# A change to a kernel

A Trainium2 kernel in raw Bass for eight cores. Each change is traced through the code before it is run; then its result is given, and at the end why.

## The inputs

From the reference program:

~~~python
kernel_name = 'mk_prb_d1_jaxref_1024_3732dc'
def setup_inputs(seed: int = 0):
    np.random.seed(seed)
    _w = jnp.asarray
    def _L0_attn_setup():
        import jax, jax.numpy as jnp
        import numpy as np
        B, T, D, H = (4, 2048, 1024, 16)
        HD = D // H
        def l2_norm(x, eps=1e-12):
            return x / jnp.maximum(jnp.linalg.norm(x, axis=-1, keepdims=True), eps)
        key = jax.random.key(seed)
        ks = jax.random.split(key, 11)
        std = 0.02
        w = lambda k, shape: jax.random.normal(k, shape, jnp.float32) * std
        return dict(x=jax.random.normal(ks[0], (B, T, D), jnp.float32), Wq=w(ks[1], (D, D)), Wk=w(ks[2], (D, D)), Wv=w(ks[3], (D, D)), Wgamma=w(ks[4], (D, H)), Wf1=w(ks[5], (D, HD)), Wf2=w(ks[6], (HD, D)), Wog1=w(ks[7], (D, HD)), Wog2=w(ks[8], (HD, D)), norm_w=jnp.ones((D,), jnp.float32), Wo=w(ks[9], (D, D)))
    _L0_attn_in = _L0_attn_setup()
    def _L0_ffn_setup():
        import jax, jax.numpy as jnp
        import numpy as np
        D_IN, D_HID = (1024, 4096)
        def _ternary(key, shape):
            return jax.random.randint(key, shape, -1, 2).astype(jnp.float32)
        def _tlin(x, w, s):
            return jnp.einsum('bsi,oi->bso', x, w) * s
        key = jax.random.key(seed)
        ks = jax.random.split(key, 12)
        inv = lambda fan: 1.0 / np.sqrt(fan).astype(np.float32)
        return {'x': jax.random.normal(ks[0], (4, 2048, D_IN), dtype=jnp.float32), 'w1_w': _ternary(ks[1], (D_HID, D_IN)), 'w1_s': jax.random.uniform(ks[2], (D_HID,), dtype=jnp.float32) * inv(D_IN), 'w2_w': _ternary(ks[3], (D_HID, D_IN)), 'w2_s': jax.random.uniform(ks[4], (D_HID,), dtype=jnp.float32) * inv(D_IN), 'h1_w': _ternary(ks[5], (D_HID, D_HID)), 'h1_s': jax.random.uniform(ks[6], (D_HID,), dtype=jnp.float32) * inv(D_HID), 'h2_w': _ternary(ks[7], (D_HID, D_HID)), 'h2_s': jax.random.uniform(ks[8], (D_HID,), dtype=jnp.float32) * inv(D_HID), 'w3_w': _ternary(ks[9], (D_IN, D_HID)), 'w3_s': jax.random.uniform(ks[10], (D_IN,), dtype=jnp.float32) * inv(D_HID)}
    _L0_ffn_in = _L0_ffn_setup()
    _d = {
        "L0_attn_x": _L0_attn_in["x"],
        "L0_attn_Wq": _L0_attn_in["Wq"],
        "L0_attn_Wk": _L0_attn_in["Wk"],
        "L0_attn_Wv": _L0_attn_in["Wv"],
        "L0_attn_Wgamma": _L0_attn_in["Wgamma"],
        "L0_attn_Wf1": _L0_attn_in["Wf1"],
        "L0_attn_Wf2": _L0_attn_in["Wf2"],
        "L0_attn_Wog1": _L0_attn_in["Wog1"],
        "L0_attn_Wog2": _L0_attn_in["Wog2"],
        "L0_attn_norm_w": _L0_attn_in["norm_w"],
        "L0_attn_Wo": _L0_attn_in["Wo"],
        "L0_ffn_w1_w": _L0_ffn_in["w1_w"],
        "L0_ffn_w1_s": _L0_ffn_in["w1_s"],
        "L0_ffn_w2_w": _L0_ffn_in["w2_w"],
        "L0_ffn_w2_s": _L0_ffn_in["w2_s"],
        "L0_ffn_h1_w": _L0_ffn_in["h1_w"],
        "L0_ffn_h1_s": _L0_ffn_in["h1_s"],
        "L0_ffn_h2_w": _L0_ffn_in["h2_w"],
        "L0_ffn_h2_s": _L0_ffn_in["h2_s"],
        "L0_ffn_w3_w": _L0_ffn_in["w3_w"],
        "L0_ffn_w3_s": _L0_ffn_in["w3_s"],
    }
    _x0 = _d["L0_attn_x"]
    _d["L0_attn_x"] = jax.random.normal(jax.random.fold_in(jax.random.key(seed), 1), (8, 4096, 1024), dtype=_x0.dtype)
    del _x0
    return _d
~~~

## The kernel

This version passes the check below. Parts that the changes do not touch are left out, as marked.

~~~python
import numpy as np
import ml_dtypes
import concourse.bass as bass
import concourse.mybir as mybir
from concourse.bass_utils import run_bass_kernel_spmd
from contextlib import ExitStack
BF16 = mybir.dt.bfloat16
F32 = mybir.dt.float32
AF = mybir.ActivationFunctionType
ALU = mybir.AluOpType
AX = mybir.AxisListType
BND = ml_dtypes.bfloat16
T, D, NH, HD, CH = 4096, 1024, 16, 64, 64
BT = 1024
NB = T // BT
NT = T // 128
SBK = 16
def _tile_ocp(w):
    din, dout = w.shape
    dc, oc = din // 128, dout // 128
    return np.ascontiguousarray(
        w.reshape(dc, 128, oc, 128).transpose(2, 1, 0, 3).reshape(oc, 128, dc * 128))
def host_prepare(inputs):
# ... lines 24 to 47 left out
    cm["actc"] = np.tile(np.array([[1e-5, 1.0, 4e-5, 0.0]], np.float32), (128, 1))
# ... lines 49 to 59 left out
def declare_io(nc):
    d = {}
    def di(name, shape, dtype, kind="ExternalInput"):
        d[name] = nc.dram_tensor(name, list(shape), dtype, kind=kind).ap()
# ... lines 64 to 70 left out
    di("w12", (16, 128, 4096), F32)
    di("h1t", (32, 128, 4096), F32)
    di("h2t", (32, 128, 4096), F32)
    di("w3t", (8, 128, 4096), F32)
    di("wot", (8, 128, 1024), F32)
    for nm, n in (("s1", 32), ("s2", 32), ("sh1", 32), ("sh2", 32), ("s3", 8), ("nw", 8)):
        di(nm, (128, n), F32)
    di("actc", (128, 4), F32)
    di("mask", (128, 128), BF16)
    di("lcum", (128, 128), BF16)
    di("ident", (128, 128), BF16)
    di("y", (8, 128, T), F32, kind="ExternalOutput")
    for nm in ("hd1", "hd2", "hd3"):
        di(nm, (32, 128, T), BF16, kind="Internal")
    di("pd", (64, 2, 64, 8, 64), BF16, kind="Internal")
    for nm in ("nd", "ed"):
        di(nm, (64, 16, 64, 64), BF16, kind="Internal")
    di("fmd", (NT, 128, 2048), BF16, kind="Internal")
    di("vd", (64, 2, 64, 512), BF16, kind="Internal")
    di("kd", (64, 2, 64, 512), BF16, kind="Internal")
    di("ond", (8, 128, T), BF16, kind="Internal")
    return d
def unit_places():
    pre, place, tail = list(range(16)), {}, []
    n = 16
    for tk in range(NT):
        b = tk // 8
        cnt = ((1, 1, 0, 1, 1, 1, 1), (1, 1, 1, 1, 1, 1, 2), (1, 1, 1, 1, 1, 1, 2), (1, 1, 0, 1, 1, 1, 1))[b]
        for k in range(7):
            place[tk, k] = list(range(n, n + cnt[k]))
            n += cnt[k]
    tail = list(range(n, 256))
    return pre, place, tail
def build_program():
    nc = bass.Bass("TRN2", target_bir_lowering=False)
    io = declare_io(nc)
    stack = ExitStack()
    PRE, PLACE, TAIL = unit_places()
    def unit_ot(nu):
        u = nu % 64
        return (u // 2, u % 2) if nu >= 4 else (u % 2, u // 2)
    def sem(name):
        return stack.enter_context(nc.semaphore("s_" + name))
    def sem2(name):
        return [sem(name + "0"), sem(name + "1")]
    def sem3(name):
        return [sem(name + "0"), sem(name + "1"), sem(name + "2")]
    def sem4(name):
        return [sem(name + "%d" % i) for i in range(4)]
    def sb(name, shape, dtype, st):
        return st.enter_context(nc.sbuf_tensor(name, shape, dtype))
    with stack:
# ... lines 123 to 138 left out
        dn01 = stack.enter_context(nc.psum_tensor("dn01", [128, 1024], F32))
        b23 = stack.enter_context(nc.psum_tensor("b23", [128, 1024], F32))
        b45 = stack.enter_context(nc.psum_tensor("b45", [128, 1024], F32))
        b67 = stack.enter_context(nc.psum_tensor("b67", [128, 1024], F32))
        with ExitStack() as st:
# ... lines 144 to 161 left out
            xn0 = sb("xn0", [128, 8, BT], BF16, st)
            xn = [xn0, sb("xn1", [128, 8, BT], BF16, st)]
            fm = [sb("fm%d" % i, [128, 24, 128], BF16, st) for i in range(2)]
            npt = sb("npt", [128, 2, 2, 8, 64], BF16, st)
# ... lines 166 to 173 left out
        HB = [sb("HB%d" % i, [128, 32 * BT], BF16, stack) for i in range(2)]
        with ExitStack() as st:
            E = sb("E", [128, 4096], F32, st)
            N = sb("N", [128, 4096], BF16, st)
# ... lines 178 to 201 left out
        E_STORES = 8 * SBK
        s_const, s_pw, s_wqkv = sem("const"), sem("pw"), sem3("wqkv")
        s_wl = sem3("wl")
        s_xl, s_bn, s_mv, s_lnr, s_rs, s_xnm, s_xT = (
            sem2("xl"), sem("bn"), sem("mv"), sem("lnr"), sem("rs"), sem("xnm"), sem("xt"))
        s_id, s_xp, s_actc = sem("id"), [sem("xp%d" % i) for i in range(8)], sem("actc")
        s_z, s_zc, s_q, s_qa, s_k, s_ka, s_ksq = (
            sem("z"), sem("zc"), sem("q"), sem("qa"), sem("k"), sem("ka"), sem("ksq"))
        s_ss, s_ssm, s_rl, s_rn, s_kn = sem("ss"), sem("ssm"), sem("rl"), sem("rn"), sem("kn")
        s_gm, s_ga, s_gp, s_v, s_vc, s_vs = (
            sem("gm"), sem("ga"), sem("gp"), sem("v"), sem("vc"), sem2("vs"))
        s_gk, s_abs, s_ez, s_ln1, s_mn, s_gkb = (
            sem("gk"), sem("abs"), sem("ez"), sem("ln1"), sem("mn"), sem("gkb"))
        s_c1, s_gs, s_ep, s_em, s_ea = sem("c1"), sem("gs"), sem("ep"), sem("em"), sem("ea")
        s_kb, s_eg, s_ab, s_pk = sem("kb"), sem("eg"), sem("ab"), sem("pk")
        s_xe, s_pT, s_fk, s_fa, s_fq = sem("xe"), sem("pT"), sem("fk"), sem("fa"), sem("fq")
        s_dr, s_dm, s_dc, s_ks, s_fs = sem("dr"), sem("dm"), sem("dc"), sem2("ks"), sem2("fs")
        s_oT, s_oe = sem("oT"), sem("oe")
        s_ap, s_ape, s_ns = sem("ap"), sem("ape"), sem("ns")
        s_l1a, s_l1b, s_l1t, s_l1h = sem("l1a"), sem("l1b"), sem("l1t"), sem("l1h")
        s_hs, s_hl, s_hm, s_hg = sem3("hs"), sem2("hl"), sem("hm"), sem("hg")
        s_nl, s_inv, s_e16, s_es = sem("nl"), sem("inv"), sem("e16"), sem("es")
# ... lines 224 to 232 left out
        def chunk_place(h):
            c, pos = h // 7, h % 7
            return (c, pos) if c < 64 else (None, pos)
        def pe_unit(e, nu, both=True):
            b, u = nu // 64, nu % 64
# ... lines 238 to 243 left out
            if nu == 0:
                e.wait_ge(s_xe, 4)
            if nu == 2 or (u == 0 and b):
                e.wait_ge(s_xe, 8 * (b + 1))
            if nu >= 2:
                e.wait_ge(s_l1t, nu - 1)
            for dc in range(8):
                mm = e.matmul(dn01[:, bk * 512:bk * 512 + 512], r[:, w + dc * 128:w + dc * 128 + 128],
                              xn[b % 2][:, dc, ts * 512:ts * 512 + 512], start=(dc == 0), stop=(dc == 7))
            mm.then_inc(s_l1a, 1)
            if not both:
                return
            pe_unit_b(e, nu)
        def pe_unit_b(e, nu):
            b, u = nu // 64, nu % 64
            oc, ts = unit_ot(nu)
            bk = nu % 2
            r = ring[nu // 4 % 3]
            if nu >= 2:
                e.wait_ge(s_l1h, nu - 1)
            w = (oc % 2) * 2048 + 1024
            for dc in range(8):
                mm = e.matmul(b23[:, bk * 512:bk * 512 + 512], r[:, w + dc * 128:w + dc * 128 + 128],
                              xn[b % 2][:, dc, ts * 512:ts * 512 + 512], start=(dc == 0), stop=(dc == 7))
            mm.then_inc(s_l1b, 1)
        def pe_proj(e, tk, kind):
            b, c0 = tk // 8, (tk % 8) * 128
            for hf in range(2):
                for dc in range(8):
                    mm = e.matmul(b45[:, hf * 512:hf * 512 + 512], xn[b % 2][:, dc, c0:c0 + 128],
                                  wqkv[:, kind, dc, hf * 512:hf * 512 + 512], start=(dc == 0), stop=(dc == 7))
            return mm
        def pe_xnt(e, j):
            P = b45 if j >= 8 or j % 2 == 0 else b67
            e.wait_ge(s_xnm, j + 1)
            if 2 <= j < 8:
                e.wait_ge(s_xe, j - 1)
            for dc in range(8):
                mm = e.matmul(P[:, dc * 128:dc * 128 + 128], xnt_of(j)[:, dc * 128:dc * 128 + 128], ident[:],
                              start=True, stop=True)
            mm.then_inc(s_xT, 1)
        def pe_pack(e, tk, kind):
            if kind == 0:
# ... lines 287 to 293 left out
            for p in range(8):
                m = kind * 1024 + p * 128
                mm = e.matmul(b67[:, p * 128:p * 128 + 128], pack[tk % 2][:, m:m + 128], ident[:],
                              start=True, stop=True)
            mm.then_inc(s_pT, 1)
        def pe_dec(e):
            e.wait_ge(s_dr, 2 * SBK * NT)
            e.wait_ge(s_ape, 2 * NT)
            for p in range(8):
                mm = e.matmul(b67[:, p * 64:p * 64 + 64], decr[:, p * 128:p * 128 + 128], ident[0:64, 0:64],
                              start=True, stop=True, skip_group_check=True)
            mm.then_inc(s_dm, 1)
        def pe_ap(e, tk, half):
            F = fm[tk % 2]
            for pl in range(4):
                p = half * 4 + pl
                for hp in range(2):
                    r0 = hp * 64
                    o0 = hp * 512 + pl * 128
                    for c in range(2):
                        mm = e.matmul(b67[c * 64:c * 64 + 64, o0:o0 + 128], F[r0:r0 + 64, p, c * 64:c * 64 + 64],
                                      F[r0:r0 + 64, 8 + p:24:8, c * 64:c * 64 + 64],
                                      start=True, stop=True, tile_position=(r0, c * 64), skip_group_check=True)
            mm.then_inc(s_ap, 1)
        def tensor_p1(e):
# ... lines 319 to 328 left out
            for tk in range(NT):
                b, c0 = tk // 8, (tk % 8) * 128
                if tk % 8 == 0:
                    e.wait_ge(s_xe, 8 * (b + 1))
                if tk:
                    e.wait_ge(s_ep, tk)
                    e.wait_ge(s_em, tk)
                    e.wait_ge(s_gs, tk)
                else:
                    e.wait_ge(s_wqkv[0], 8 * SBK)
                pe_proj(e, tk, 0).then_inc(s_q, 1)
                if tk >= 2:
                    e.wait_ge(s_ape, 2 * (tk - 1))
                if tk % 4 == 0:
                    if tk == 0:
                        e.wait_ge(s_pw, 3 * SBK)
                    for dc in range(8):
                        mm = e.matmul(b67[:, 0:512], f1og1[:, dc * 128:dc * 128 + 128],
                                      xn[b % 2][:, dc, c0:c0 + 512], start=(dc == 0), stop=(dc == 7))
                    mm.then_inc(s_z, 1)
                for dc in range(8):
                    mm = e.matmul(b67[:, 512:528], xn[b % 2][:, dc, c0:c0 + 128], wgam[:, dc * 16:dc * 16 + 16],
                                  start=(dc == 0), stop=(dc == 7))
                mm.then_inc(s_gm, 1)
# ... lines 353 to 367 left out
                if tk == 0:
                    e.wait_ge(s_wqkv[2], 8 * SBK)
                pe_proj(e, tk, 2).then_inc(s_v, 1)
                if not PLACE[tk, 2]:
                    pe_unit_b(e, PLACE[tk, 1][0])
# ... lines 373 to 378 left out
                for hf in range(2):
                    mm = e.matmul(b45[:, hf * 512:hf * 512 + 512], zog[0:64, tk * 128:tk * 128 + 128],
                                  f2og2[0:64, hf * 512:hf * 512 + 512], start=True, stop=True)
                mm.then_inc(s_gk, 1)
# ... lines 383 to 397 left out
                if tk + 8 < NT:
                    e.wait_ge(s_xe, tk + 9)
                for hf in range(2):
                    mm = e.matmul(b45[:, hf * 512:hf * 512 + 512], lcum[:], gkb[:, hf * 512:hf * 512 + 512],
                                  start=True, stop=True)
                mm.then_inc(s_c1, 1)
# ... lines 404 to 423 left out
        def pe_half_group(e, Gd, half):
# ... lines 425 to 427 left out
            if half == 0:
# ... lines 429 to 432 left out
                if Gd < 2:
                    e.wait_ge(s_l1t, 256)
                else:
                    e.wait_ge(s_hg, Gd - 1)
            for dc in range(half * 16, half * 16 + 16):
# ... lines 438 to 442 left out
        def tensor_p2(e):
            for Gd in range(256):
                pe_half_group(e, Gd, 0)
                pe_half_group(e, Gd, 1)
        def pe_chain(e, c, pos):
            tk, cp = c // 2, c % 2
            tb = tk % 2
            if pos == 0:
                if cp == 0:
                    e.wait_ge(s_rr[tb], 8 * SBK * (tk // 2 + 1))
                if c == 0:
                    e.wait_ge(s_bi, 1)
                    e.wait_ge(s_l1h, 256)
                else:
                    e.wait_ge(s_g, c)
                    e.wait_ge(s_S, c)
# ... lines 459 to 469 left out
            if pos == 2:
                e.wait_ge(s_B, c + 1)
                if c == 0:
                    e.wait_ge(s_em, NT)
                    e.wait_ge(s_ep, NT)
                else:
                    e.wait_ge(s_U, c)
                for p in range(8):
                    for hp in range(2):
                        r0 = hp * 64
                        mm = e.matmul(b45[r0:r0 + 64, p * 64:p * 64 + 64], er[tb][r0:r0 + 64, cp, p, :],
                                      Bsb[r0:r0 + 64, p * 64:p * 64 + 64],
                                      start=True, stop=True, tile_position=(r0, r0), skip_group_check=True)
                mm.then_inc(s_um, 1)
            if pos == 4:
# ... lines 485 to 487 left out
                for p in range(8):
                    for hp in range(2):
                        r0 = hp * 64
                        o0 = 64 - r0
                        e.matmul(b67[r0:r0 + 64, p * 64:p * 64 + 64], kr[tb][r0:r0 + 64, cp, p * 64:p * 64 + 64],
                                 Usb[r0:r0 + 64, p * 64:p * 64 + 64],
                                 start=True, stop=True, tile_position=(r0, r0), skip_group_check=True)
# ... lines 495 to 500 left out
                for hp in range(2):
                    o0 = 64 - hp * 64
                    mm = e.matmul(b45[o0:o0 + 64, 512:1024], zog[64:128, c * 64:c * 64 + 64],
                                  f2og2[64:128, hp * 512:hp * 512 + 512],
                                  start=True, stop=True, tile_position=(64, o0), skip_group_check=True)
                mm.then_inc(s_og, 1)
        def pe_ot(e, tk, hf):
            if hf == 0:
                e.wait_ge(s_on, tk + 1)
            if tk or hf:
                e.wait_ge(s_oe, 2 * tk + hf)
            for i in range(4):
                m = hf * 512 + i * 128
                mm = e.matmul(b67[:, 512 + i * 128:640 + i * 128], gt[tk % 2][:, m:m + 128], ident[:],
                              start=True, stop=True, skip_group_check=True)
            mm.then_inc(s_oT, 1)
        def turn_place(h):
            t, q = h // 14 - 1, h % 14
            return (t, q - 4) if 0 <= t < NT and q in (4, 5) else (None, None)
        def tensor_p3(e):
            for h in range(512):
                pe_half_group(e, 256 + h // 2, h % 2)
                c, pos = chunk_place(h)
                if c is not None:
                    pe_chain(e, c, pos)
                tk, hf = turn_place(h)
                if tk is not None:
                    pe_ot(e, tk, hf)
        def tensor_p4(e):
# ... lines 530 to 533 left out
            for m in range(32):
                blk, oc = m // 8, m % 8
                slot, n = 320 + m, 8 + blk
                pf, pw = (dn01, b23) if m % 2 == 0 else (b45, b67)
                e.wait_ge(s_wl[slot % 3], SBK * (slot // 3 + 1))
                if oc == 0:
# ... lines 540 to 561 left out
        def xb_of(j):
            if j >= 8:
                return xb[j % 2]
            return (xb[0], xb[1], za, ksq, kn, npt[:].rearrange("p a b c d -> p (a b c d)").bitcast(F32), pack[0][:, 0:2048].bitcast(F32), pack[1][:, 0:2048].bitcast(F32))[j]
        def xnt_of(j):
            return xnt[j % 2] if j >= 6 else (xnt[0], xnt[1], em, ep, ea, gkb)[j]
        def dve_ln_stats(e, j):
            x = xb_of(j)
            if j < 8:
                e.wait_ge(s_xp[j], SBK)
            else:
                e.wait_ge(s_xl[j % 2], SBK * (j // 2 - 3))
            if j:
# ... lines 575 to 581 left out
        def dve_ln_norm(e, j):
            e.wait_ge(s_rs, j + 1)
            e.wait_ge(s_mv, j + 1)
            if j >= 6:
                e.wait_ge(s_xT, j - 5 if j < 8 else j - 1)
            e.tensor_scalar(xnt_of(j)[:], xb_of(j)[:], mv[:, (j % 2) * 2:(j % 2) * 2 + 1],
                            rst[:, j % 2:j % 2 + 1], op0=ALU.subtract, op1=ALU.mult).then_inc(s_xnm, 1)
        def dve_unit(e, nu):
            oc, ts = unit_ot(nu)
            bk, O = nu % 2, (nu // 64) * 32 + oc
            e.wait_ge(s_l1b, nu + 1)
            e.wait_ge(s_l1t, nu + 1)
            if ts == 0 and O >= 3:
                e.wait_ge(s_hs[O % 3], SBK * (O // 3))
            e.scalar_tensor_tensor(hst[O % 3][:, ts * 512:ts * 512 + 512], b23[:, bk * 512:bk * 512 + 512],
                                   s2c[:, oc:oc + 1], tsl[bk][:], op0=ALU.mult, op1=ALU.mult).then_inc(s_l1h, 1)
        def dve_ape(e, tk, half):
            n = 2 * tk + half
            e.wait_ge(s_ap, n + 1)
            if half == 0 and tk:
                e.wait_ge(s_ns, 12 * SBK * tk)
            e.tensor_tensor(npt[:, half].rearrange("p a h t -> p h a t"),
                            b67[:].rearrange("p (h a t) -> p h a t", h=8, a=2),
                            mask[:].rearrange("p (a t) -> p a t", a=2).unsqueeze(1).broadcast_to((128, 8, 2, 64)),
                            op=ALU.mult).then_inc(s_ape, 1)
        def dve_fm(e, tk, kind):
            pb = tk % 2
            e.wait_ge(s_pT, 3 * tk + kind + 1)
            if kind == 2 and tk >= 2:
                e.wait_ge(s_fs[pb], SBK * (tk // 2))
            e.tensor_copy(fm[pb][:, kind * 8:kind * 8 + 8, :].rearrange("p a b -> p (a b)"),
                          b67[:]).then_inc(s_fk if kind == 0 else s_fq, 1)
        def vector_p1(e):
            for j in range(9):
                if j < 8:
                    dve_ln_stats(e, j)
                if j:
                    dve_ln_norm(e, j - 1)
            e.wait_ge(s_const, 8 * SBK)
            for nu in PRE[0:2]:
                dve_unit(e, nu)
            for nu in PRE[2:8]:
                dve_unit(e, nu)
            dve_ln_stats(e, 8)
            for nu in PRE[8:10]:
                dve_unit(e, nu)
            dve_ln_norm(e, 8)
            for nu in PRE[10:]:
                dve_unit(e, nu)
            for tk in range(NT):
# ... lines 632 to 642 left out
                e.wait_ge(s_ss, tk + 1)
                e.tensor_scalar(ss[:], ss[:], 1e-24, None, op0=ALU.max).then_inc(s_ssm, 1)
                if PLACE[tk, 2]:
                    for nu in PLACE[tk, 1]:
                        dve_unit(e, nu)
                e.wait_ge(s_ga, tk + 1)
                if tk:
                    e.wait_ge(s_eg, tk)
                e.tensor_scalar(gp[:], tg[:], -0.5, -0.5, op0=ALU.mult, op1=ALU.add).then_inc(s_gp, 1)
                e.wait_ge(s_v, tk + 1)
                if tk >= 2:
                    e.wait_ge(s_vs[pb], 2 * SBK * (tk // 2))
                e.tensor_copy(vb[pb][:], b45[:]).then_inc(s_vc, 1)
                for nu in PLACE[tk, 2] or PLACE[tk, 1]:
                    dve_unit(e, nu)
                if tk:
                    dve_fm(e, tk - 1, 2)
                e.wait_ge(s_abs, tk + 1)
                if tk:
                    e.wait_ge(s_gkb, tk)
                e.tensor_scalar(mn[:], b45[:], 0.0, None, op0=ALU.min).then_inc(s_mn, 1)
                if tk:
                    dve_ape(e, tk - 1, 0)
                e.wait_ge(s_mn, tk + 1)
                e.wait_ge(s_ln1, tk + 1)
                if tk:
                    e.wait_ge(s_gs, tk)
                    e.wait_ge(s_c1, tk)
                e.tensor_tensor(gkb[:], mn[:], za[:], op=ALU.subtract).then_inc(s_gkb, 1)
                e.wait_ge(s_rn, tk + 1)
                e.wait_ge(s_ka, tk + 1)
                if tk:
                    e.wait_ge(s_ab, tk)
                e.tensor_tensor(h16(kn[:]), h16(kb[pb][:]), rn[:].unsqueeze(-1).broadcast_to((128, 16, 64)),
                                op=ALU.mult).then_inc(s_kn, 1)
                if j < NT:
                    dve_ln_norm(e, j)
                for nu in PLACE[tk, 3] + PLACE[tk, 4]:
                    dve_unit(e, nu)
                if tk:
                    dve_ape(e, tk - 1, 1)
                e.wait_ge(s_c1, tk + 1)
                e.wait_ge(s_gkb, tk + 1)
                e.wait_ge(s_em, tk + 1)
                e.wait_ge(s_ep, tk + 1)
                e.tensor_tensor(za[:], b45[:], gkb[:], op=ALU.add).then_inc(s_gs, 1)
                for nu in PLACE[tk, 5]:
                    dve_unit(e, nu)
# ... lines 691 to 741 left out
        def dve_chain(e, c, pos):
# ... lines 743 to 751 left out
            if pos == 4:
                kd = b67[:, 0:512].rearrange("p (a b) -> p a b", a=8)
                S3 = Sst[:].rearrange("p (a b) -> p a b", a=8)
                e.wait_ge(s_pu, c + 1)
# ... lines 756 to 764 left out
        def dve_gstat(e, tk):
            g = gt[tk % 2]
            e.wait_ge(s_gm2[tk % 2], 4 * SBK * (tk // 2 + 1))
            if tk:
                e.wait_ge(s_gv, tk)
            e.bn_stats(gst[:, 0:6], g[:, 0:512]).then_inc(s_gb, 1)
            e.bn_stats(gst[:, 6:12], g[:, 512:1024]).then_inc(s_gb, 1)
            e.wait_ge(s_gb, 2 * (tk + 1))
            if tk:
                e.wait_ge(s_on, tk)
            e.bn_aggr(gmv[:], gst[:]).then_inc(s_gv, 1)
        def dve_oln(e, tk):
            g = gt[tk % 2]
            e.wait_ge(s_gr, tk + 1)
            e.wait_ge(s_gv, tk + 1)
            e.tensor_scalar(g[:], g[:], gmv[:, 0:1], grs[:, 0:1],
                            op0=ALU.subtract, op1=ALU.mult).then_inc(s_on, 1)
        def vector_p3(e):
            e.wait_ge(s_es, E_STORES)
            e.memset(Sst[:], 0.0).then_inc(s_bi, 1)
            e.wait_ge(s_bi, 1)
            for h in range(452):
                c, pos = chunk_place(h)
                if c is not None:
                    dve_chain(e, c, pos)
                if h == 450:
                    dve_gstat(e, NT - 1)
                if h == 451:
                    dve_oln(e, NT - 1)
        def vector_p4(e):
            e.wait_ge(s_wo, 8 * SBK)
            for oc in range(8):
                w = wo[:, oc, :].rearrange("p (a b) -> p a b", b=128)
                e.tensor_tensor(w, w, nwc[:].unsqueeze(-1).broadcast_to((128, 8, 128)),
                                op=ALU.mult).then_inc(s_wn, 1)
            for n in range(64):
                m, ts = n // 2, n % 2
                oc = m % 8
                pf, pw = (dn01, b23) if m % 2 == 0 else (b45, b67)
                b = xy[n % 4]
                e.wait_ge(s_fF, n + 1)
                e.wait_ge(s_fx[n % 4], SBK * (n // 4 + 1))
                e.scalar_tensor_tensor(b, pf[:, ts * 512:ts * 512 + 512], s3c[:, oc:oc + 1], b,
                                       op0=ALU.mult, op1=ALU.add).then_inc(s_y1, 1)
                e.wait_ge(s_y1, n + 1)
                e.wait_ge(s_fW, n + 1)
                e.tensor_tensor(b, b, pw[:, ts * 512:ts * 512 + 512], op=ALU.add).then_inc(s_y, 1)
        def act_rstd(e, j):
            r = rst[:, j % 2:j % 2 + 1]
            e.wait_ge(s_mv, j + 1)
            e.activation(r, mv[:, (j % 2) * 2 + 1:(j % 2) * 2 + 2], AF.Ln, bias=actc[:, 0:1]).then_inc(s_lnr, 1)
            e.wait_ge(s_lnr, j + 1)
            e.activation(r, r, AF.Exp, scale=-0.5).then_inc(s_rs, 1)
        def act_xe(e, j):
            P = b45 if j >= 8 or j % 2 == 0 else b67
            b, c0 = j // 8, (j % 8) * 128
            e.wait_ge(s_xT, j + 1)
            e.copy(xn[b % 2][:, :, c0:c0 + 128], P[:].rearrange("p (a b) -> p a b", a=8)).then_inc(s_xe, 1)
        def act_dec(e):
            e.wait_ge(s_dm, 1)
            e.copy(dec[:].rearrange("q c p -> q p c"),
                   b67[:, 0:512].rearrange("q (p c) -> q p c", c=64)).then_inc(s_dc, 1)
        def act_fa(e, tk):
            pb = tk % 2
            e.wait_ge(s_pT, 3 * tk + 2)
            if tk >= 2:
                e.wait_ge(s_fs[pb], SBK * (tk // 2))
            e.copy(fm[pb][:, 8:16, :].rearrange("p a b -> p (a b)"), b67[:]).then_inc(s_fa, 1)
        def act_unit(e, nu):
            oc, bk = unit_ot(nu)[0], nu % 2
            e.wait_ge(s_l1a, nu + 1)
            if nu >= 2:
                e.wait_ge(s_l1h, nu - 1)
            e.activation(tsl[bk][:], dn01[:, bk * 512:bk * 512 + 512], AF.Silu,
                         scale=s1c[:, oc:oc + 1]).then_inc(s_l1t, 1)
        def act_xload(e, j):
            e.dma_start(out=xb_of(j)[:], in_=io["x"][j * 128:j * 128 + 128, :]).then_inc(s_xp[j], SBK)
        def scalar_p1(e):
            e.dma_start(out=actc[:], in_=io["actc"][:]).then_inc(s_actc, SBK)
            e.dma_start(out=ident[:], in_=io["ident"][:]).then_inc(s_id, SBK)
            for j in range(8):
                act_xload(e, j)
            e.wait_ge(s_actc, SBK)
            for j in range(8):
                act_rstd(e, j)
                if 0 < j < 5:
                    act_xe(e, j - 1)
            e.wait_ge(s_const, 8 * SBK)
            for nu in PRE[0:2]:
                act_unit(e, nu)
            for j in range(4, 8):
                act_xe(e, j)
            for nu in PRE[2:10]:
                act_unit(e, nu)
            act_rstd(e, 8)
            for nu in PRE[10:]:
                act_unit(e, nu)
            for tk in range(NT):
                pb, j = tk % 2, tk + 9
                e.wait_ge(s_q, tk + 1)
                if tk >= 2:
                    e.wait_ge(s_pk, tk - 1)
                e.activation(qb[pb][:], b45[:], AF.Silu).then_inc(s_qa, 1)
                if tk % 4 == 0:
                    e.wait_ge(s_z, tk // 4 + 1)
                    e.copy(zog[:, tk * 128:tk * 128 + 512], b67[:, 0:512]).then_inc(s_zc, 1)
                e.wait_ge(s_gm, tk + 1)
                if tk:
                    e.wait_ge(s_gp, tk)
                e.activation(tg[:], b67[:, 512:528], AF.Tanh, scale=0.5).then_inc(s_ga, 1)
                for nu in PLACE[tk, 0]:
                    act_unit(e, nu)
                e.wait_ge(s_k, tk + 1)
                if tk >= 2:
                    e.wait_ge(s_kn, tk - 1)
                e.activation(kb[pb][:], b45[:], AF.Silu).then_inc(s_ka, 1)
                e.wait_ge(s_ka, tk + 1)
                if tk:
                    e.wait_ge(s_ss, tk)
                    e.wait_ge(s_gkb, tk)
                e.square(ksq[:], kb[pb][:]).then_inc(s_ksq, 1)
                for nu in PLACE[tk, 1]:
                    act_unit(e, nu)
                if tk:
                    act_fa(e, tk - 1)
                for nu in PLACE[tk, 2]:
                    act_unit(e, nu)
                e.wait_ge(s_gk, tk + 1)
                if tk:
                    e.wait_ge(s_gkb, tk)
                    e.wait_ge(s_ea, tk)
                e.activation(za[:], b45[:], AF.Abs).then_inc(s_abs, 1)
                e.wait_ge(s_abs, tk + 1)
                e.activation(za[:], za[:], AF.Exp, scale=-1.0).then_inc(s_ez, 1)
                e.wait_ge(s_ez, tk + 1)
                e.activation(za[:], za[:], AF.Ln, bias=actc[:, 1:2]).then_inc(s_ln1, 1)
                if j < NT:
                    act_rstd(e, j)
                e.wait_ge(s_ssm, tk + 1)
                if tk:
                    e.wait_ge(s_kn, tk)
                e.activation(rn[:], ss[:], AF.Ln).then_inc(s_rl, 1)
                e.wait_ge(s_rl, tk + 1)
                e.activation(rn[:], rn[:], AF.Exp, scale=-0.5).then_inc(s_rn, 1)
                for nu in PLACE[tk, 3]:
                    act_unit(e, nu)
                if tk + 8 < NT:
                    act_xe(e, tk + 8)
                for nu in PLACE[tk, 4]:
                    act_unit(e, nu)
                e.wait_ge(s_c1, tk + 1)
                if tk:
                    e.wait_ge(s_pk, tk)
                    e.wait_ge(s_dr, 2 * SBK * tk)
                e.activation(ep[:], b45[:], AF.Exp).then_inc(s_ep, 1)
                if tk:
                    e.wait_ge(s_kb, tk)
                e.activation(em[:], b45[:], AF.Exp, scale=-1.0).then_inc(s_em, 1)
                for nu in PLACE[tk, 5]:
                    act_unit(e, nu)
                e.wait_ge(s_gs, tk + 1)
                if tk:
                    e.wait_ge(s_ab, tk)
                e.activation(ea[:], za[:], AF.Exp).then_inc(s_ea, 1)
                for nu in PLACE[tk, 6]:
                    act_unit(e, nu)
            for k, nu in enumerate(TAIL):
                if k == 0:
                    e.wait_ge(s_v, NT)
                if k < 8:
                    dma_hload(e, 0, 4 * k, 4 * k + 4)
                act_unit(e, nu)
                if k == 3:
                    act_fa(e, NT - 1)
                if k == 10:
                    act_dec(e)
        def act_gelu(e, Gd):
            k, G = Gd // 256, Gd % 256
            oc, ts, bk = (G % 64) // 2, G % 2, Gd % 2
            O = 128 + Gd // 2
            e.wait_ge(s_hm, Gd + 1)
            if ts == 0:
                e.wait_ge(s_hs[O % 3], SBK * (O // 3))
            e.activation(hst[O % 3][:, ts * 512:ts * 512 + 512], dn01[:, bk * 512:bk * 512 + 512], AF.Gelu,
                         scale=(sh1c if k == 0 else sh2c)[:, oc:oc + 1]).then_inc(s_hg, 1)
        def act_hstore(e, Gd):
            k, blk, oc, O = 1 + Gd // 256, (Gd % 256) // 64, (Gd % 64) // 2, 128 + Gd // 2
            e.wait_ge(s_hg, Gd + 1)
            e.dma_start(out=hds[k][oc, :, blk * BT:blk * BT + BT], in_=hst[O % 3][:]).then_inc(s_hs[O % 3], SBK)
        def scalar_p2(e):
            for Gd in range(256):
                act_gelu(e, Gd)
                if Gd % 2:
                    act_hstore(e, Gd)
                J, ts = Gd // 2, Gd % 2
                g, q = J // 14, J % 14
                if g < 8 and q in (11, 12):
                    if q == 11 and ts == 0:
                        e.wait_ge(s_inv, 126 * (g + 1))
                    c = ((q - 11) * 2 + ts) * 1024
                    e.copy(N[:, c:c + 1024], E[:, c:c + 1024]).then_inc(s_e16, 1)
        def act_chain(e, c, pos):
            tk, cp = c // 2, c % 2
            if pos == 2:
                e.wait_ge(s_um, c + 1)
                e.copy(Usb[:], b45[:, 0:512]).then_inc(s_U, 1)
                if cp == 0 and tk:
                    act_grs(e, tk - 1)
            if pos == 4:
                e.wait_ge(s_og, c + 1)
                if c:
                    e.wait_ge(s_g, c)
                e.activation(th[:], b45[:, 512:1024], AF.Tanh, scale=0.5).then_inc(s_th, 1)
        def act_oe(e, tk, hf):
            e.wait_ge(s_oT, 2 * tk + hf + 1)
            if hf == 0 and tk:
                e.wait_ge(s_os, SBK * tk)
            e.copy(oT[:, hf * 4:hf * 4 + 4, :].rearrange("p a b -> p (a b)"), b67[:, 512:1024]).then_inc(s_oe, 1)
        def act_grs(e, tk):
            e.wait_ge(s_gv, tk + 1)
            e.activation(grs[:], gmv[:, 1:2], AF.Ln, bias=actc[:, 2:3]).then_inc(s_gl, 1)
            e.wait_ge(s_gl, tk + 1)
            e.activation(grs[:], grs[:], AF.Exp, scale=-0.5).then_inc(s_gr, 1)
# ... lines 988 to 1000 left out
                    act_grs(e, NT - 1)
        def slot_free(e, n):
            m = n - 3
            if m < 0:
                return
            if m < 64:
                e.wait_ge(s_l1b, 4 * (m + 1))
            elif m < 320:
                e.wait_ge(s_hm, 2 * (m - 63))
            else:
                e.wait_ge(s_fF, 2 * (m - 319))
        def slot_load(e, n):
            slot_free(e, n)
            if n < 64:
                src = io["w12"][n % 16]
            elif n < 192:
                src = io["h1t"][(n - 64) % 32]
            elif n < 320:
                src = io["h2t"][(n - 192) % 32]
            else:
                src = io["w3t"][(n - 320) % 8]
            e.dma_start(out=ring[n % 3][:], in_=src).then_inc(s_wl[n % 3], SBK)
        def gpsimd_all(e):
            slot_load(e, 0)
            for i in range(4):
                e.wait_ge(s_xp[i], SBK)
            slot_load(e, 1)
            for i in range(4, 8):
                e.wait_ge(s_xp[i], SBK)
            slot_load(e, 2)
            e.dma_start(out=f1og1[:], in_=io["f1og1"][:]).then_inc(s_pw, SBK)
            e.dma_start(out=f2og2[:], in_=io["f2og2"][:]).then_inc(s_pw, SBK)
            e.dma_start(out=wgam[:], in_=io["wgam"][:]).then_inc(s_pw, SBK)
            e.wait_ge(s_xnm, 8)
            for kind, nm in enumerate(("wq", "wk", "wv")):
                for dc in range(8):
                    e.dma_start(out=wqkv[:, kind, dc, :], in_=io[nm][dc]).then_inc(s_wqkv[kind], SBK)
                for n in ((3,), (4,), (5,))[kind]:
                    slot_load(e, n)
            for n in range(6, 352):
                if n == 311:
                    e.wait_ge(s_os, SBK * NT)
                    e.wait_ge(s_S, 64)
                if 311 <= n < 319:
                    e.dma_start(out=wo[:, n - 311, :], in_=io["wot"][n - 311]).then_inc(s_wo, SBK)
                slot_load(e, n)
        def sp_hstore(e, O):
            blk, oc = O // 32, O % 32
            e.wait_ge(s_l1h, 2 * (O + 1) if O else 3)
            e.dma_start(out=hds[0][oc, :, blk * BT:blk * BT + BT], in_=hst[O % 3][:]).then_inc(s_hs[O % 3], SBK)
        def dma_hload(e, n, d0, d1):
            k, blk = n // 4, n % 4
            if d0 == 0:
                Oe = k * 128 + blk * 32 + 32
                for i in range(3):
                    e.wait_ge(s_hs[i], SBK * ((Oe - i + 2) // 3))
                if 2 <= n < 10:
                    e.wait_ge(s_hm, 64 * (n - 1))
                if n >= 10:
                    e.wait_ge(s_fF, 16 * (n - 9))
            for dc in range(d0, d1):
                e.dma_start(out=HB[(n + 1) % 2][:, dc * BT:dc * BT + BT],
                            in_=hds[k][dc, :, blk * BT:blk * BT + BT]).then_inc(s_hl[n % 2], SBK)
        def sp_units(e, us):
            for nu in us:
                if nu % 2:
                    sp_hstore(e, nu // 2)
        def sp_xload(e, j):
            e.wait_ge(s_xnm, j - 1)
            e.dma_start(out=xb[j % 2][:], in_=io["x"][j * 128:j * 128 + 128, :]).then_inc(s_xl[j % 2], SBK)
        def sp_kd(e, tk):
            pb = tk % 2
            e.wait_ge(s_kt, tk + 1)
            for c in range(2):
                e.dma_start(out=io["kd"][2 * tk + c].rearrange("h s w -> s h w"),
                            in_=kt[pb][c * 64:c * 64 + 64, :].rearrange("p (h w) -> p h w", h=2)).then_inc(s_ks[pb], SBK)
        def sp_decr(e, tk):
            e.wait_ge(s_ep, tk + 1)
            for c in range(2):
                e.dma_start(out=decr[2 * tk + c:2 * tk + c + 1, :],
                            in_=ep[c * 64 + 63:c * 64 + 64, :]).then_inc(s_dr, SBK)
        def sp_fmd(e, tk):
            pb = tk % 2
            e.wait_ge(s_fa, tk + 1)
            e.wait_ge(s_fq, tk + 1)
            e.dma_start(out=io["fmd"][tk], in_=fm[pb][:, 8:24, :].rearrange("p a b -> p (a b)")).then_inc(s_fs[pb], SBK)
        def sp_npt(e, tk):
            e.wait_ge(s_ape, 2 * (tk + 1))
            for c in range(2):
                for hf in range(2):
                    e.dma_start(out=io["pd"][2 * tk + c, :, :, hf * 4:hf * 4 + 4, :].rearrange("h s p t -> s h (p t)"),
                                in_=npt[c * 64:c * 64 + 64, hf, 1].rearrange("s (h p) t -> s h (p t)", h=2)
                                ).then_inc(s_ns, SBK)
                    for hp in range(2):
                        u = hp * 8 + hf * 4
                        e.dma_start(out=io["nd"][2 * tk + c, u:u + 4].rearrange("u s t -> s u t"),
                                    in_=npt[c * 64:c * 64 + 64, hf, 0, hp * 4:hp * 4 + 4, :]).then_inc(s_ns, SBK)
        def sync_p1(e):
# ... lines 1099 to 1110 left out
                    sp_kd(e, tk - 1)
                sp_units(e, PLACE[tk, 0])
                sp_units(e, PLACE[tk, 1])
                e.wait_ge(s_vc, tk + 1)
                for c in range(2):
                    e.dma_start(out=io["vd"][2 * tk + c].rearrange("h s w -> s h w"),
                                in_=vb[pb][c * 64:c * 64 + 64, :].rearrange("p (h w) -> p h w", h=2)
                                ).then_inc(s_vs[pb], SBK)
                for k in (2, 3, 4):
                    sp_units(e, PLACE[tk, k])
                if tk:
                    sp_fmd(e, tk - 1)
                    sp_npt(e, tk - 1)
                for k in (5, 6):
                    sp_units(e, PLACE[tk, k])
            for k, nu in enumerate(TAIL):
                if k == 2:
                    sp_decr(e, NT - 1)
                    sp_kd(e, NT - 1)
                sp_units(e, (nu,))
                if k == 7:
                    sp_fmd(e, NT - 1)
                    sp_npt(e, NT - 1)
                if k == 15:
                    for s, v in ((s_kn, NT), (s_ab, NT), (s_pk, NT), (s_kb, NT), (s_eg, NT), (s_dm, 1),
                                 (s_gkb, NT), (s_c1, NT), (s_gs, NT), (s_ss, NT), (s_ksq, NT), (s_xT, NT), (s_pT, 3 * NT),
                                 (s_vs[0], 32 * SBK), (s_vs[1], 32 * SBK),
                                 (s_ks[0], 32 * SBK), (s_ks[1], 32 * SBK), (s_kt, NT)):
                        e.wait_ge(s, v)
        def sp_nload(e, g):
            if g:
                e.wait_ge(s_es, SBK * g)
            e.dma_start(out=N[:], in_=io["nd"][8 * g:8 * g + 8].rearrange("c u s t -> (c u) (s t)")).then_inc(s_nl, SBK)
        def sp_estore(e, g):
            e.wait_ge(s_e16, 4 * (g + 1))
            e.dma_start(out=io["ed"][8 * g:8 * g + 8].rearrange("c u s t -> (c u) (s t)"), in_=N[:]).then_inc(s_es, SBK)
        def sp_records(e, tk):
            tb = tk % 2
            if tk >= 2:
                e.wait_ge(s_pu, 2 * (tk - 1))
            c2 = slice(2 * tk, 2 * tk + 2)
            for dst, src in ((fmr[tb][:].rearrange("p a b -> p (a b)"), io["fmd"][tk]),
                             (kr[tb][:], io["kd"][c2].rearrange("c h s w -> (h s) c w")),
                             (vr[tb][:], io["vd"][c2].rearrange("c h s w -> (h s) c w")),
                             (pr[tb][:].rearrange("p c a b -> p c (a b)"),
                              io["pd"][c2].rearrange("c h s p t -> (h s) c (p t)"))):
                e.dma_start(out=dst, in_=src).then_inc(s_rr[tb], SBK)
# ... lines 1158 to 1162 left out
        def sync_p2(e):
            e.wait_ge(s_l1b, 256)
            e.wait_ge(s_fs[0], 16 * SBK)
            e.wait_ge(s_fs[1], 16 * SBK)
# ... lines 1167 to 1180 left out
        def sync_p3(e):
            for h in range(512):
# ... lines 1183 to 1188 left out
                J = h // 4
# ... lines 1190 to 1202 left out
        def sp_gmove(e, c):
            tk, cp = c // 2, c % 2
            e.wait_ge(s_g, c + 1)
            if cp == 0 and tk >= 2:
                e.wait_ge(s_oT, 2 * (tk - 1))
            for hp in range(2):
                r0 = 64 - hp * 64
                e.dma_start(out=gt[tk % 2][cp * 64:cp * 64 + 64, hp * 512:hp * 512 + 512],
                            in_=gw[r0:r0 + 64, :]).then_inc(s_gm2[tk % 2], SBK)
        def sp_oln(e, hh, i):
            if hh >= 3:
                e.wait_ge(s_fW, 16 * ((hh - 3) // 2) + 15 + (hh - 3) % 2)
            e.dma_start(out=oln[hh % 3][:, 2 * i:2 * i + 2, :],
                        in_=io["ond"][2 * i:2 * i + 2, :, hh * 512:hh * 512 + 512].rearrange("d f t -> f d t")
                        ).then_inc(s_ol[hh % 3], SBK)
        def sp_fx(e, n):
            m, ts = n // 2, n % 2
            blk, oc = m // 8, m % 8
            if n >= 4:
                e.wait_ge(s_ys[n % 4], SBK * (n // 4))
            t0 = blk * BT + ts * 512
            e.dma_start(out=xy[n % 4], in_=io["xT"][oc * 128:oc * 128 + 128, t0:t0 + 512]).then_inc(s_fx[n % 4], SBK)
# ... lines 1225 to 1247 left out
            def _(e):
                tensor_p1(e)
                tensor_p2(e)
                tensor_p3(e)
                tensor_p4(e)
            @block.vector
            def _(e):
                vector_p1(e)
                vector_p2(e)
                vector_p3(e)
                vector_p4(e)
            @block.scalar
            def _(e):
                scalar_p1(e)
                scalar_p2(e)
                scalar_p3(e)
            @block.gpsimd
            def _(e):
                gpsimd_all(e)
            @block.sync
            def _(e):
                sync_p1(e)
                sync_p2(e)
                sync_p3(e)
                sync_p4(e)
    return nc
def kernel(**inputs):
# ... lines 1275 to 1277 left out
    for b in range(8):
# ... lines 1279 to 1281 left out
        in_maps.append(m)
    res = run_bass_kernel_spmd(nc, in_maps, core_ids=list(range(8)))
    outs = []
    for b in range(8):
# ... lines 1286 to 1289 left out
~~~

## The check

Each version is built for the chip and then run in the instruction-level simulator with its race detector on. The run must end, and the outputs must be finite and agree with the reference within bounds. A version can fail by a data race, a semaphore race, a deadlock, NaN or inf, wrong values, a read of memory that it has not written, or a refusal by the build. The simulator fills memory that was never written with NaN and refuses most reads of bytes that still belong to an earlier tile. The race detector takes semaphore waits and drains, with what follows from them, as order. Queue order serves between TensorE's matmuls and transposes, except in the row-tile case below; on another engine it does not order a compute instruction's write after an earlier compute instruction's read, whatever the distance. It also counts as data races, when nothing orders them, two engines on one PSUM bank and 32-partition quadrant, reads included; two matmuls from different row tiles of one tiling mode into one bank and quadrant; and two Pool instructions in which different Q7 cores both read or both write the same 16 partitions, the cores being counted from each operand's start partition. A wait on an engine's compute instruction covers its earlier compute instructions. Most reads of SBUF or PSUM bytes last written under another tensor's name are refused, padding included.

## Change 1, to the kernel above

~~~diff
--- before.py
+++ after.py
@@ -604,6 +604,10 @@
                             b67[:].rearrange("p (h a t) -> p h a t", h=8, a=2),
                             mask[:].rearrange("p (a t) -> p a t", a=2).unsqueeze(1).broadcast_to((128, 8, 2, 64)),
                             op=ALU.mult).then_inc(s_ape, 1)
+        def dve_xe(e, j):
+            b, c0 = j // 8, (j % 8) * 128
+            e.wait_ge(s_xT, j + 1)
+            e.tensor_copy(xn[b % 2][:, :, c0:c0 + 128], b45[:].rearrange("p (a b) -> p a b", a=8)).then_inc(s_xe, 1)
         def dve_fm(e, tk, kind):
             pb = tk % 2
             e.wait_ge(s_pT, 3 * tk + kind + 1)
@@ -663,6 +667,8 @@
                 e.tensor_scalar(mn[:], b45[:], 0.0, None, op0=ALU.min).then_inc(s_mn, 1)
                 if tk:
                     dve_ape(e, tk - 1, 0)
+                if tk + 8 < NT:
+                    dve_xe(e, tk + 8)
                 e.wait_ge(s_mn, tk + 1)
                 e.wait_ge(s_ln1, tk + 1)
                 if tk:
@@ -816,7 +822,7 @@
             e.wait_ge(s_lnr, j + 1)
             e.activation(r, r, AF.Exp, scale=-0.5).then_inc(s_rs, 1)
         def act_xe(e, j):
-            P = b45 if j >= 8 or j % 2 == 0 else b67
+            P = b45 if j % 2 == 0 else b67
             b, c0 = j // 8, (j % 8) * 128
             e.wait_ge(s_xT, j + 1)
             e.copy(xn[b % 2][:, :, c0:c0 + 128], P[:].rearrange("p (a b) -> p a b", a=8)).then_inc(s_xe, 1)
@@ -842,11 +848,14 @@
         def scalar_p1(e):
             e.dma_start(out=actc[:], in_=io["actc"][:]).then_inc(s_actc, SBK)
             e.dma_start(out=ident[:], in_=io["ident"][:]).then_inc(s_id, SBK)
-            for j in range(8):
+            for j in range(4):
                 act_xload(e, j)
             e.wait_ge(s_actc, SBK)
             for j in range(8):
                 act_rstd(e, j)
+                if j == 1:
+                    for i in range(4, 8):
+                        act_xload(e, i)
                 if 0 < j < 5:
                     act_xe(e, j - 1)
             e.wait_ge(s_const, 8 * SBK)
@@ -865,6 +874,12 @@
                 if tk >= 2:
                     e.wait_ge(s_pk, tk - 1)
                 e.activation(qb[pb][:], b45[:], AF.Silu).then_inc(s_qa, 1)
+                if tk == NT - 2:
+                    e.wait_ge(s_l1b, 192)
+                    e.wait_ge(s_v, 24)
+                    dma_hload(e, 0, 24, 28)
+                if tk == NT - 1:
+                    dma_hload(e, 0, 0, 4)
                 if tk % 4 == 0:
                     e.wait_ge(s_z, tk // 4 + 1)
                     e.copy(zog[:, tk * 128:tk * 128 + 512], b67[:, 0:512]).then_inc(s_zc, 1)
@@ -878,6 +893,10 @@
                 if tk >= 2:
                     e.wait_ge(s_kn, tk - 1)
                 e.activation(kb[pb][:], b45[:], AF.Silu).then_inc(s_ka, 1)
+                if tk == NT - 2:
+                    dma_hload(e, 0, 28, 32)
+                if tk == NT - 1:
+                    dma_hload(e, 0, 4, 8)
                 e.wait_ge(s_ka, tk + 1)
                 if tk:
                     e.wait_ge(s_ss, tk)
@@ -908,8 +927,6 @@
                 e.activation(rn[:], rn[:], AF.Exp, scale=-0.5).then_inc(s_rn, 1)
                 for nu in PLACE[tk, 3]:
                     act_unit(e, nu)
-                if tk + 8 < NT:
-                    act_xe(e, tk + 8)
                 for nu in PLACE[tk, 4]:
                     act_unit(e, nu)
                 e.wait_ge(s_c1, tk + 1)
@@ -932,7 +949,7 @@
                 if k == 0:
                     e.wait_ge(s_v, NT)
                 if k < 8:
-                    dma_hload(e, 0, 4 * k, 4 * k + 4)
+                    dma_hload(e, 0, 8 + 2 * k, 10 + 2 * k)
                 act_unit(e, nu)
                 if k == 3:
                     act_fa(e, NT - 1)
@@ -1021,8 +1038,10 @@
                 src = io["w3t"][(n - 320) % 8]
             e.dma_start(out=ring[n % 3][:], in_=src).then_inc(s_wl[n % 3], SBK)
         def gpsimd_all(e):
+            for i in range(2):
+                e.wait_ge(s_xp[i], SBK)
             slot_load(e, 0)
-            for i in range(4):
+            for i in range(2, 4):
                 e.wait_ge(s_xp[i], SBK)
             slot_load(e, 1)
             for i in range(4, 8):
@@ -1050,7 +1069,7 @@
             e.dma_start(out=hds[0][oc, :, blk * BT:blk * BT + BT], in_=hst[O % 3][:]).then_inc(s_hs[O % 3], SBK)
         def dma_hload(e, n, d0, d1):
             k, blk = n // 4, n % 4
-            if d0 == 0:
+            if d0 == (24 if n == 0 else 0):
                 Oe = k * 128 + blk * 32 + 32
                 for i in range(3):
                     e.wait_ge(s_hs[i], SBK * ((Oe - i + 2) // 3))
~~~

### Trace

1. Hunks in order.
- `dve_xe`: new helper; waits `s_xT`, reads `b45`, writes `xn[b % 2]`, increments `s_xe` from the vector queue.
- `vector_p1`: calls `dve_xe(e, tk + 8)` after `dve_ape(e, tk - 1, 0)` and before the `gkb` subtract.
- `act_xe`: the `j >= 8` choice of `P` goes.
- `scalar_p1` head: x loads 4..7 move behind `act_rstd(1)`.
- `scalar_p1` loop: at tk=30 and tk=31, early `dma_hload` pieces into `HB[1]` (dc 24..27, 28..31, 0..3, 4..7).
- `act_xe(e, tk + 8)` leaves the scalar queue.
- TAIL pieces become `8 + 2 * k, 10 + 2 * k`.
- `gpsimd_all`: `slot_load(e, 0)` now follows `s_xp[0]` and `s_xp[1]`.
- `dma_hload`: its waits fire at d0 24 for n=0, at d0 0 otherwise.

2. Operands of `dve_xe`. The output is `xn[...][:, :, c0:c0 + 128]`, bf16 in SBUF, [128, 8, 128]; the input is `b45` viewed [128, 8, 128], fp32 in PSUM. VectorE may read PSUM with one PSUM input, and the write goes to SBUF. Counts match at 1024. `tensor_copy(vb[pb][:], b45[:])` already has this form. Legal.

3. Is the source written first? `pe_xnt` for j >= 8 uses `P = b45` and ends in `mm.then_inc(s_xT, 1)`. At tk=0, j=8: `s_xT >= 9`, which is transpose 8. It needs `s_xnm >= 9`, met by `dve_ln_norm(e, 8)` inside the PRE section of the same vector queue. At tk=10, j=18 needs `s_xnm >= 19`; `dve_ln_norm(e, 18)` ran at tk=9. At tk=23, j=31 was normalised at tk=22. Norm j = tk+9 of the present trip comes after `dve_xe`, but the transpose needs only tk+8. No cycle through `s_xnm`.

4. Could other vector work behind `dve_xe` be what the PE needs before transpose tk+8? The call of `pe_xnt` in the loop lies in the left-out part of `tensor_p1`, between the `s_gk` matmul and `if tk + 8 < NT: e.wait_ge(s_xe, tk + 9)`. Candidates ahead of it:
- Units of PLACE 3 and 4: each needs `s_l1h >= nu - 1`, that is unit nu-2. For counts (1,1,0,1,1,1,1), at tk=0 the units are 16, 17, none, 18, 19. Unit 18 needs unit 16, and unit 19 needs unit 17, which the vector queue does in `PLACE[tk, 2] or PLACE[tk, 1]`, ahead of `dve_xe`. In the eight-unit trips unit 4 needs the unit of place 2, also ahead.
- `pe_ap(tk - 1, 1)` needs `b67` released by `dve_ape(tk - 1, 0)`, which is ahead.
- A wait on `s_gkb` ahead of the transpose would close a cycle, since `gkb` is now behind `dve_xe`. The printed matmul that needs `gkb` is the `lcum` one, after the `s_xe` wait. Whether the `s_gkb` wait sits before or after the transpose is left out. The printed lines show no cycle.

5. Bank use of `b45`. Readers before the transpose are ACT `Abs` and DVE `mn`; `mn` waits `s_abs`, and precedes `dve_xe` on the vector queue. After it, the PE's `lcum` matmul into `b45` is held by `s_xe >= tk + 9`, now met by the vector copy. ACT's next `b45` read, `ep`, waits `s_c1 >= tk + 1`, which follows that matmul. No second engine meets the copy in these banks.

6. Semaphore `s_xe` now has two incrementing engines: ACT for 1..8, DVE for 9..32. Could DVE's ninth land while ACT's eighth is pending, so that a wait is met by the wrong one? `if nu == 2 ...: e.wait_ge(s_xe, 8 * (b + 1))` makes the PE see 8 before unit 2. Transpose 8 in the tk loop comes later in the PE queue, and `dve_xe(8)` waits for it. The eight ACT increments are ordered before the ninth.

7. Overwrite of `xn`. At tk=8, j=16 writes `xn[0]`. Its readers are units 0..63 and the projections of tk 0..7. PRE has 16 units and the first eight trips 48, so unit 63 is issued by the end of tk=7. The wait on `s_xT >= 17` covers the PE's earlier instructions. At tk=16, j=24 writes `xn[1]`, and units 64..127 end with tk=15. ACT's old writes of `xn[0]` precede those PE reads through `s_xe`. Ordered.

8. The removed scalar block carried only `s_xT >= tk + 9`. ACT's writes `ep` and `em` wait `s_c1`, a later PE instruction, so nothing is lost there. `act_rstd` relies on `s_mv`, unchanged. The `P` simplification matters only for j >= 8, for which no printed `act_xe` call remains.

9. Startup. `act_rstd(1)` waits `s_mv >= 2`, from `dve_ln_stats(1)`, which of the loads needs only 0 and 1. Loads 0..3 are issued before the loop, so loads 4..7 go out without needing themselves. Their targets `kn`, `npt` and `pack` have no earlier printed writer. Pool's waits on `s_xp[0..7]` are all met eventually, and Pool feeds nothing that stats 0 and 1 wait for.

10. Early `dma_hload(e, 0, 24, 28)`. `HB` is allocated after the first inner stack closes, so it aliases first-phase buffers. `HB[1]` holds 32 pieces of 1024 × 2 = 2048 bytes, 64 KiB. The old code loaded it from TAIL step 0 behind `s_v >= NT`, so its bytes must be dead then. `wqkv` is 3 × 8 × 1024 × 2 = 48 KiB and `xn0` is 8 × 1024 × 2 = 16 KiB, 64 KiB together. The allocation lines before `xn0` are left out; the old waits and new constants agree with `wqkv` in pieces 0..23 and `xn0` in 24..31.

11. Are the waits enough under that layout? `xn0` is last read for block 2: units 128..191 and tk 16..23. `e.wait_ge(s_l1b, 192)` covers units to 191; `s_v >= 24` covers the tk 23 V projection and everything earlier on the PE queue, `gm` and Q included. Its last writers, `dve_xe` j=16..23, precede the PE reads. Blocks 3 and TAIL read `xn[1]`. Pieces 0..7 are kind 0 of `wqkv`; at tk=31 they are issued after `s_q >= 32`, the final Q projection. Pieces 8..23 stay behind `s_v >= NT`. Each piece is clear of its last reader.

12. Coverage and source: 24..27, 28..31, 0..3, 4..7, then 8..9 up to 22..23: all 32, once each, so `s_hl[0]` still gets 32 × 16. The first call has d0 = 24 and takes the `s_hs` waits 11, 11, 10 × 16, which cover stores O = 0..31. Later calls follow on the same queue. The consumer's wait in `pe_half_group` is left out; a partial count there would depend on the piece order, and no printed line shows one. At tk=30 all these waits are already reachable, so ACT does not stall forever.

13. Weighing. No printed line yields a race, a cycle or a wrong value. The riskiest access is the early write into the `xn0` bytes, closed by `e.wait_ge(s_l1b, 192)` with `e.wait_ge(s_v, 24)`. Remaining doubt is the left-out `s_gkb` placement and the exact alias map. The forecast is that the version passes.

Verdict before the run: it passes the check (chance of passing: 82 in 100).

### Result

The version passed the check. It also gave the right result on a Trainium2 chip.

## Why change 1 passed

A near version deadlocked:

~~~text
DeadlockException: Deadlock detected!
simulate(): machine quiescent with 5 timeline(s) still parked — deadlock:
  Core 0: PE waits for DVE, DVE waits for PE.
  Core 0: PE is stuck at I-2363 (EventSemaphore, just before kernel.py:251): s_xe (Sem160) is 15 and must be >= 16. DVE I-36097 (TensorCopy, kernel.py:610) would add 1, but comes 4 instructions after I-36093, where DVE is stuck; 16 more instructions would add to it.
  Core 0: DVE is stuck at I-36093 (EventSemaphore, just before kernel.py:603): s_ap (Sem174) is 12 and must be >= 13. PE I-2398 (Matmult, kernel.py:314) would add 1, but comes 35 instructions after I-2363, where PE is stuck; 51 more instructions would add to it.
[cut]
~~~

From that version to this one:

~~~diff
--- before.py
+++ after.py
@@ -92,6 +92,6 @@
     return d
 def unit_places():
-    pre, place, tail = list(range(20)), {}, []
-    n = 20
+    pre, place, tail = list(range(16)), {}, []
+    n = 16
     for tk in range(NT):
         b = tk // 8
@@ -849,9 +849,12 @@
             e.dma_start(out=actc[:], in_=io["actc"][:]).then_inc(s_actc, SBK)
             e.dma_start(out=ident[:], in_=io["ident"][:]).then_inc(s_id, SBK)
-            for j in range(8):
+            for j in range(4):
                 act_xload(e, j)
             e.wait_ge(s_actc, SBK)
             for j in range(8):
                 act_rstd(e, j)
+                if j == 1:
+                    for i in range(4, 8):
+                        act_xload(e, i)
                 if 0 < j < 5:
                     act_xe(e, j - 1)
@@ -1148,5 +1151,5 @@
                     sp_fmd(e, NT - 1)
                     sp_npt(e, NT - 1)
-                if k == 11:
+                if k == 15:
                     for s, v in ((s_kn, NT), (s_ab, NT), (s_pk, NT), (s_kb, NT), (s_eg, NT), (s_dm, 1),
                                  (s_gkb, NT), (s_c1, NT), (s_gs, NT), (s_ss, NT), (s_ksq, NT), (s_xT, NT), (s_pT, 3 * NT),
~~~

The change could most easily have broken on the order inside one vector trip: `dve_xe(e, tk + 8)` follows `dve_ape(e, tk - 1, 0)`, which waits for the PE's `pe_ap`. The PE must therefore not need that trip's `s_xe` count before that `pe_ap`. The rule comes from the code: `if nu == 2 or (u == 0 and b)` makes unit 64 wait for `s_xe` 16.

`list(range(16))` and `n = 16` keep this right. The first eight trips place 6 units each, so 16 + 48 = 64: unit 63 falls in tk=7 and unit 64 in tk=8. There the `tk % 8 == 0` wait already asks for 16, and `e.wait_ge(s_xe, tk + 9)` of tk=7, earlier on the PE queue, has already passed at 16. The other two hunks do not touch this: the x loads are issued before the tk loop, and `k == 15` only names the last step of a TAIL that grows from 12 units to 16.

The near version starts at 20. Tk=7 then begins at 20 + 42 = 62, so unit 64 falls in its place 3. The message shows the cycle. `s_xe` is 15: eight ACT copies plus `dve_xe` 8 to 14. `dve_xe(15)` sits 4 instructions behind the wait for `s_ap` 13, which is `dve_ape(6, 0)`. The matmul that would raise `s_ap` is 35 instructions behind the stuck unit. The exact place of that `pe_ap` call is left out; the message supplies it.

The trace in hindsight. The forecast was right, but the nearest break was not tested. Step 4 decided it: it looked for a cycle through `dve_xe` and tested unit releases, `pe_ap` and `s_gkb`, but not the `s_xe` wait at unit 64. Step 6 quotes that wait only for the handover from ACT to DVE, and step 7 counts 16 + 48 = 64 only for the overwrite of `xn`; neither joins the two. Step 13 names the `HB[1]` write as the riskiest access. Steps 4, 10, 11 and 12 rested on left-out lines: the transpose's place among the PE's waits, the alias map and the `s_hl` wait. The simulator result shows that none of these breaks this version, and the chip run gave right values.

To carry over. When a copy that feeds a block's counter moves to a queue behind another engine's work, count in which trip the first consumer of the next block falls, and check that it does not stand ahead of that work.
